# A change to a kernel

A Trainium2 kernel in raw Bass. Each change is traced through the code before it is run; then its result is given, and at the end why.

## The inputs

The reference program's inputs, by name, type and shape:

~~~text
L0_attn_x: float32 [4, 1024, 256]
L0_attn_norm1_w: float32 [256]
L0_attn_Wx: float32 [256, 256]
L0_attn_Wy: float32 [256, 256]
L0_attn_conv_w: float32 [4, 256]
L0_attn_conv_b: float32 [256]
L0_attn_Wi: float32 [256, 256]
L0_attn_Wa: float32 [256, 256]
L0_attn_lam: float32 [256]
L0_attn_Wo: float32 [256, 256]
L0_attn_norm2_w: float32 [256]
L0_attn_Wg: float32 [256, 1024]
L0_attn_Wu: float32 [256, 1024]
L0_attn_Wd: float32 [1024, 256]
L0_ffn_W1: float32 [256, 1024]
L0_ffn_b1: float32 [1024]
L0_ffn_W2: float32 [1024, 256]
L0_ffn_b2: float32 [256]
~~~

## The kernel

This version passes the check below. Parts that the changes do not touch are left out, as marked.

~~~python
from contextlib import ExitStack
import concourse.bass as bass
from concourse import mybir
FP32 = mybir.dt.float32
FP32R = mybir.dt.float32r
ACT = mybir.ActivationFunctionType
ALU = mybir.AluOpType
P = 128
T = 512
TT = T // P
TAPS = 4
LOOKBACK = TAPS - 1
RMS_EPS = 1e-6
# ... lines 14 to 16 left out
SLOTS = 2
LAG_UP = 10
LAG_DOWN = 11
DMA = 16
def griffin_mlp_kernel(nc, x, norm1_w, Wx, Wy, conv_w, conv_b, Wi, Wa, lam, Wo, norm2_w, Wg, Wu, Wd,
                       W1, b1, W2, b2, out):
    B, S, D = x.shape
    H = Wg.shape[1]
    KD = D // P
    KH = H // P
    PAIRS = TT // 2
    CHUNKS = B * S // T
    UNITS = CHUNKS * KH
    assert S == 2 * T and KD == 2 and 2 * D == T and KH == 8
    x_dram = x.rearrange("b s d -> (b s) d").rearrange("(c t p) d -> c p t d", t=TT, p=P)
    out_dram = out.rearrange("b s d -> (b s) d").rearrange("(c t p) d -> c p t d", t=2, p=P)
    ctx = ExitStack()
    with ctx:
        def sb(name, shape, dt=FP32):
            return ctx.enter_context(nc.sbuf_tensor(name, shape, dt))
        def sem(name):
            return ctx.enter_context(nc.semaphore(name))
        dram = {"x": Wx, "y": Wy, "a": Wa, "i": Wi, "o": Wo, "g": Wg, "u": Wu, "d": Wd, "1": W1, "2": W2}
        w_hi, w_lo = {}, {}
# ... lines 41 to 45 left out
        tT_hi = sb("tT_hi", [P, KD, T], FP32R)
        tT_lo = sb("tT_lo", [P, KD, T], FP32R)
        mT_hi = sb("mT_hi", [P, KD, T], FP32R)
        mT_lo = sb("mT_lo", [P, KD, T], FP32R)
# ... lines 50 to 56 left out
        uT_hi = sb("uT_hi", [P, KD, T], FP32R)
        uT_lo = sb("uT_lo", [P, KD, T], FP32R)
        xs = [sb(f"xs{i}", [P, TT, D]) for i in range(2)]
        h1 = [sb("h1_0", [P, TT, D])]
# ... lines 61 to 66 left out
        normed = sb("normed", [P, TT, D])
        xb = sb("xb", [P, KD, T])
        decay = sb("decay", [P, KD, T])
        inp = sb("inp", [P, KD, T])
# ... lines 71 to 82 left out
        NV = 16 + KH
        vec_rows = sb("vec_rows", [NV, P])
        vecs = sb("vecs", [P, NV])
        ident = sb("ident", [P, P])
        b2_rows = sb("b2_rows", [P, D])
        minus_half = sb("minus_half", [P, TT])
        half_c = sb("half_c", [P, KD])
        sp = sb("sp", [P, 5, KD])
        ss1 = sb("ss1", [P, TT])
        ss2 = sb("ss2", [P, TT])
        rstd1 = sb("rstd1", [P, TT])
        rstd2 = sb("rstd2", [P, TT])
# ... lines 95 to 97 left out
        xv = sb("xv", [P, KD, LOOKBACK + T])
        xtail = sb("xtail", [P, KD, LOOKBACK])
        h_last = sb("h_last", [P, KD])
        psum = [ctx.enter_context(nc.psum_tensor(f"psum{i}", [P, T], FP32)) for i in range(8)]
        GATE, UP, DOWN, SECOND, MIX = 0, 1, 2, 4, 6
# ... lines 103 to 108 left out
        def flat(tensor):
            return tensor[:, :, :].rearrange("p k n -> p (k n)")
        def pair_of(tile, q):
            return tile[:, 2 * q:2 * q + 2, :].rearrange("p t d -> p (t d)")
        def gate_bank(r):
# ... lines 114 to 119 stand in the diff
        b2_loaded = sem("b2_loaded")
        w_loaded = {n: sem(f"w_{n}_loaded") for n in dram}
# ... lines 122 to 126 left out
        vecs_transposed = sem("vecs_transposed")
        vecs_ready = sem("vecs_ready")
        lam_step = sem("lam_step")
# ... lines 130 to 135 stand in the diff
        rms1_rstd = sem("rms1_rstd")
        t_ready = sem("t_ready")
        tT_done = sem("tT_done")
        tT_hi_ready = sem("tT_hi_ready")
        tT_lo_ready = sem("tT_lo_ready")
# ... lines 141 to 143 left out
        xtail_saved = sem("xtail_saved")
        tap_done = sem("tap_done")
        taps_added = sem("taps_added")
        xb_hi_ready = sem("xb_hi_ready")
        xb_lo_ready = sem("xb_lo_ready")
        wa_done = sem("wa_done")
        wi_done = sem("wi_done")
        wy_done = sem("wy_done")
        tanh_a_ready = sem("tanh_a_ready")
        tanh_i_ready = sem("tanh_i_ready")
        a_ready = sem("a_ready")
        a_squared = sem("a_squared")
# ... lines 156 to 161 left out
        gy_ready = sem("gy_ready")
        hy_ready = sem("hy_ready")
        hy_hi_ready = sem("hy_hi_ready")
        hy_lo_ready = sem("hy_lo_ready")
        wo_done = sem("wo_done")
        h1_ready = sem("h1_ready")
        h1_squared = sem("h1_squared")
        rms2_ms = sem("rms2_ms")
        rms2_rstd = sem("rms2_rstd")
        u_ready = sem("u_ready")
        xh_ready = sem("xh_ready")
        uT_done = sem("uT_done")
        uT_hi_ready = sem("uT_hi_ready")
        uT_lo_ready = sem("uT_lo_ready")
# ... lines 176 to 202 left out
        def _(sync):
            def load_x(c):
# ... lines 205 to 210 stand in the diff
                               dram[n].rearrange("(k p) n -> p k n", p=P)).then_inc(w_loaded[n], DMA)
            def store_out(c):
                for q in range(PAIRS):
                    sync.wait_ge(out_ready, 4 * c + 2 * q + 2)
# ... lines 215 to 221 stand in the diff
                               src.rearrange("(k p) -> k p", p=P)).then_inc(vecs_loaded, DMA)
            sync.dma_start(vec_rows[VECS["cw"]:VECS["cw"] + TAPS * KD, :],
                           conv_w.rearrange("t (k p) -> (t k) p", p=P)).then_inc(vecs_loaded, DMA)
# ... lines 225 to 229 left out
            sync.dma_start(b2_rows[:, :], b2.partition_broadcast(P)).then_inc(b2_loaded, DMA)
# ... lines 231 to 237 left out
                store_out(c)
            for i in range(2):
# ... lines 240 to 252 stand in the diff
                nc.tensor.matmul(dst, hi, w_lo[n][:, k, :], start=False, stop=False, skip_group_check=True)
                return nc.tensor.matmul(dst, lo, w_hi[n][:, k, :], start=False, stop=stop, skip_group_check=True)
            def transposed(src, done):
                for f in range(KD):
                    for tt in range(TT):
# ... lines 258 to 263 stand in the diff
                return slice(tt * P, (tt + 1) * P)
            def split_done(*names):
                for n in names:
                    pe.wait_ge(hi_split[n], pieces[n])
                    pe.wait_ge(lo_split[n], pieces[n])
# ... lines 269 to 275 stand in the diff
            def mix_x(c):
# ... lines 277 to 282 stand in the diff
                    pe.wait_ge(x1T_lo_ready, 2 * (c - 2) + 2)
                for m in range(KD):
                    product(psum[bank + m][:, :], "a", m, mT_hi, mT_lo).then_inc(wa_done, 1)
            def mix_input(c, bank=MIX):
                for m in range(KD):
                    if bank == MIX:
                        pe.wait_ge(tanh_a_ready, 2 * c + m + 1)
                    product(psum[bank + m][:, :], "i", m, mT_hi, mT_lo).then_inc(wi_done, 1)
            def mix_y(c, bank=MIX):
                for m in range(KD):
                    if bank == MIX:
                        pe.wait_ge(tanh_i_ready, 2 * c + m + 1)
                    product(psum[bank + m][:, :], "y", m, tT_hi, tT_lo).then_inc(wy_done, 1)
            def mix_out(c, bank=MIX):
                pe.wait_ge(hy_lo_ready, 2 * c + 2)
                for tt in range(TT):
                    for k in range(KD):
                        last = product_by_tokens(half_bank(bank, tt), "o", k, mT_hi[:, k, toks(tt)],
                                                 mT_lo[:, k, toks(tt)], k == 0 and tt % 2 == 0, k == KD - 1)
                    if tt % 2:
# ... lines 303 to 310 stand in the diff
                if c + 2 < CHUNKS:
                    pe.wait_ge(tap_done, 2 * (c + 2) + 2)
                elif c + 1 < CHUNKS:
                    pe.wait_ge(uT_lo_ready, 2 * (c + 1) + 2)
# ... lines 315 to 317 left out
            def gate_up(r):
                c, m = divmod(r, KH)
# ... lines 320 to 329 stand in the diff
                    pe.wait_ge(hid_hi_ready, r - LAG_UP)
                product(up_bank(r)[:, :], "u", m, uT_hi, uT_lo).then_inc(up_done, 1)
            def down(r):
# ... lines 333 to 339 stand in the diff
                    last = product_by_tokens(half_bank(DOWN, tt), "d", m, gu_hi[:, r % SLOTS, toks(tt)],
                                             gu_lo[:, r % SLOTS, toks(tt)], m == 0 and tt % 2 == 0, m == KH - 1)
                last.then_inc(d_done, 1)
# ... lines 343 to 358 left out
            def mlp_down(w):
# ... lines 360 to 365 left out
                for tt in range(TT):
                    last = product_by_tokens(half_bank(second_bank(c), tt), "2", m, hid_hi[:, w % SLOTS, toks(tt)],
                                             hid_lo[:, w % SLOTS, toks(tt)], m == 0 and tt % 2 == 0, m == KH - 1)
                last.then_inc(e_done, 1)
            def units(r):
                return 0 <= r < UNITS
            def round_of(r):
# ... lines 373 to 390 stand in the diff
                    split_done("1", "2")
                if r == UNITS + 2:
                    mlp_down(r - LAG_DOWN)
                if units(r - LAG_UP):
# ... lines 395 to 397 left out
                if mixing and m == 0 and p >= 1:
                    mix_x(n)
                if m == 1 and 1 <= p <= CHUNKS:
# ... lines 401 to 450 stand in the diff
                    last = nc.scalar.activation(flat(decay)[:, tt * D:(tt + 1) * D], xs[c % 2][:, tt, :], ACT.Square,
                                                accum_out=ss1[:, tt:tt + 1])
                last.then_inc(x_squared, 1)
            def split_hi(dst, done, ready, c):
# ... lines 455 to 460 stand in the diff
                    act.wait_ge(hy_ready, 2 * c)
                nc.scalar.activation(xv[:, m, LOOKBACK:LOOKBACK + T], psum[MIX + m][:, :],
# ... lines 463 to 481 stand in the diff
                                         scale=0.5).then_inc(tanh_i_ready, 1)
            def exp_decay(c):
                for m in range(KD):
                    act.wait_ge(tanh_a_ready, 2 * c + m + 1)
                    nc.scalar.activation(decay[:, m, :], decay[:, m, :], ACT.Exp, bias=half_c[:, m:m + 1],
                                         scale=half_c[:, m:m + 1]).then_inc(a_ready, 1)
            def square_decay(c):
                act.wait_ge(xtail_saved, c + 1)
                for m in range(KD):
                    act.wait_ge(a_ready, 2 * c + m + 1)
                    nc.scalar.activation(xv[:, m, 0:T], decay[:, m, :], ACT.Square).then_inc(a_squared, 1)
            def gate_scale(c):
                for m in range(KD):
                    act.wait_ge(gate_room, 2 * c + m + 1)
                    nc.scalar.activation(xv[:, m, 0:T], xv[:, m, 0:T], ACT.Sqrt,
                                         scale=-0.25).then_inc(gate_ready, 1)
            def hy_hi(c):
                for m in range(KD):
                    act.wait_ge(hy_ready, 2 * c + m + 1)
                    nc.scalar.activation(mT_hi[:, m, :], gy[:, m, :], ACT.Copy).then_inc(hy_hi_ready, 1)
            def gelu_y(c, bank=MIX):
                if c >= 1:
                    act.wait_ge(hy_lo_ready, 2 * c)
                for m in range(KD):
                    act.wait_ge(wy_done, 2 * c + m + 1)
# ... lines 507 to 519 stand in the diff
                    act.wait_ge(gu_lo_ready, r - SLOTS + 1)
                nc.scalar.activation(gu_raw[:, r % SLOTS, :], gate_bank(r)[:, :],
                                     ACT.Gelu_apprx_tanh).then_inc(gelu_ready, 1)
            def relu(w):
                m = w % KH
                bank = psum[w % 2] if w + LAG_UP >= UNITS else psum[UP]
# ... lines 526 to 543 left out
            def units(r):
                return 0 <= r < UNITS
            def round_of(r):
                p, m = divmod(r, KH)
                n = p + 1
                mixing = n < CHUNKS
                if mixing and m == 1 and p >= 1:
# ... lines 551 to 574 stand in the diff
                    if m == 2:
                        xb_hi(n)
                    if m == 3:
                        tanh_decay(n)
# ... lines 579 to 590 left out
                if mixing:
                    if m == 0 and p >= 1:
                        conv_start(n, 0)
                    if m == 4 and p >= 1:
                        gate_scale(n)
# ... lines 596 to 633 stand in the diff
                round_of(r)
        @block.vector
        def _(dve):
            def split_lo(dst, hi, hi_ready, ready, c):
                for f in range(KD):
# ... lines 639 to 644 stand in the diff
                    dve.wait_ge(xhead_ready, c + 1)
                    dve.wait_ge(xraw_ready, 2 * c + m + 1)
                    dve.wait_ge(tap_done, 2 * c + m + 1)
                else:
                    dve.wait_ge(taps_added, 6 * c + (step - 1) * KD + m + 1)
                nc.vector.scalar_tensor_tensor(
                    xb[:, m, :], xv[:, m, tap:tap + T], vec("cw", tap * KD + m), xb[:, m, :],
                    ALU.mult, ALU.add).then_inc(taps_added, 1)
# ... lines 653 to 665 stand in the diff
            def gated_input(c):
                for m in range(KD):
                    dve.wait_ge(tanh_i_ready, 2 * c + m + 1)
                    nc.vector.scalar_tensor_tensor(inp[:, m, :], inp[:, m, :], 1.0, xb[:, m, :], ALU.add,
                                                   ALU.mult).then_inc(ix_ready, 1)
            def scan_input(c, m):
                dve.wait_ge(gate_ready, 2 * c + m + 1)
                dve.wait_ge(ix_ready, 2 * c + m + 1)
                nc.vector.tensor_tensor(inp[:, m, :], inp[:, m, :], xv[:, m, 0:T], ALU.mult).then_inc(b_ready, 1)
            def scan(c, m):
                begins = c % 2 == 0
                if not begins:
                    dve.wait_ge(h_saved, 2 * c)
                dve.wait_ge(b_ready, 2 * c + m + 1)
                nc.vector.tensor_tensor_scan(xv[:, m, 0:T], decay[:, m, :], inp[:, m, :],
                                             0.0 if begins else h_last[:, m:m + 1],
                                             ALU.mult, ALU.add).then_inc(h_ready, 1)
# ... lines 683 to 694 left out
            def add_mix(c, q, bank=MIX):
                dve.wait_ge(wo_done, 2 * c + q + 1)
                nc.vector.tensor_tensor(pair_of(h1[c % 2], q), psum[bank + q][:, :], pair_of(xs[c % 2], q),
                                        ALU.add).then_inc(h1_ready, 1)
# ... lines 699 to 735 left out
            def gate_lo(r):
                dve.wait_ge(gu_hi_ready, r + 1)
                nc.vector.tensor_tensor(gu_lo[:, r % SLOTS, :], gu_raw[:, r % SLOTS, :],
                                        gu_hi[:, r % SLOTS, :].bitcast(FP32), ALU.subtract).then_inc(gu_lo_ready, 1)
# ... lines 740 to 743 left out
            def weight_lo(n, norm=None, ks=None):
                for k in range(pieces[n]) if ks is None else ks:
# ... lines 746 to 748 left out
                    if norm:
                        ins = nc.vector.scalar_tensor_tensor(dst, src, vec(norm, k), hi, ALU.mult, ALU.subtract)
                    else:
                        ins = nc.vector.tensor_tensor(dst, src, hi, ALU.subtract)
                    ins.then_inc(lo_split[n], 1)
            def units(r):
                return 0 <= r < UNITS
            def scan_both(c):
                for k in range(KD):
                    scan_input(c, k)
                for k in range(KD):
# ... lines 760 to 793 stand in the diff
                if m == 2 and first:
                    split_lo(x1T_lo, x1T_hi, x1T_hi_ready, x1T_lo_ready, f)
                if m == 2 and p == 1:
                    convolve(n, 2)
# ... lines 798 to 843 left out
            def lam_stepped(ins):
                nonlocal steps
# ... lines 846 to 855 stand in the diff
            lam_stepped(nc.vector.tensor_scalar(z, e, 2.0, None, ALU.add))
            lam_stepped(nc.vector.reciprocal(s, z))
# ... lines 858 to 893 stand in the diff
            for r in range(KH, UNITS + 2 * KH + 5):
# ... lines 895 to 912 stand in the diff
            def head(c):
                if c >= 1:
                    pool.wait_ge(hy_ready, 2 * c)
                if c % 2 == 0:
                    nc.gpsimd.memset(xv[:, :, 0:LOOKBACK], 0.0).then_inc(xhead_ready, 1)
                else:
                    pool.wait_ge(xtail_saved, c)
                    nc.gpsimd.tensor_copy(xv[:, :, 0:LOOKBACK], xtail[:, :, :]).then_inc(xhead_ready, 1)
            def tail(c):
                pool.wait_ge(xhead_ready, c + 1)
                pool.wait_ge(xraw_ready, 2 * c + 2)
# ... lines 924 to 931 stand in the diff
            def add_x_h1(c):
                pool.wait_ge(u_ready, 4 * c + 4)
                for q in range(PAIRS):
                    total = pair_of(h1[c % 2], q)
                    nc.gpsimd.tensor_tensor(total, total, pair_of(xs[c % 2], q), ALU.add).then_inc(xh_ready, 1)
# ... lines 937 to 956 left out
            def weight_hi(n, norm=None, ks=None):
                pool.wait_ge(w_loaded[n], DMA)
                for k in range(pieces[n]) if ks is None else ks:
                    nc.gpsimd.tensor_scalar(piece(flat(w_hi[n]), n, k), piece(raw_of[n], n, k),
                                            vec(norm, k) if norm else 1.0, 0.0,
                                            ALU.mult, ALU.add).then_inc(hi_split[n], 1)
            def round_of(r):
                p, m = divmod(r, KH)
                n, f, s = p + 1, p - 1, p - 2
                mixing, first, second = n < CHUNKS, 0 <= f < CHUNKS, 0 <= s < CHUNKS
                if mixing and p >= 1:
                    if m == 0:
                        head(n)
                    if m == 1:
# ... lines 971 to 976 stand in the diff
                if m == 3 and second:
                    for q in range(PAIRS):
# ... lines 979 to 981 left out
                if mixing:
# ... lines 983 to 986 left out
                    if m == 7:
                        if n + 1 < CHUNKS:
                            norm_t(n + 1)
                        add_x_h1(n)
            nc.gpsimd.memset(ident[:, :], 0.0).then_inc(ident_zero, 1)
            nc.gpsimd.memset(minus_half[:, :], -0.5)
# ... lines 993 to 1014 stand in the diff
                round_of(r)
_INS = ["L0_attn_x", "L0_attn_norm1_w", "L0_attn_Wx", "L0_attn_Wy", "L0_attn_conv_w", "L0_attn_conv_b",
# ... lines 1017 to 1037 left out
~~~

## The check

Each version is built for the chip and then run in the instruction-level simulator with its race detector on. The run must end, and the outputs must be finite and agree with the reference within bounds. A version can fail by a data race, a semaphore race, a deadlock, NaN or inf, wrong values, a read of memory that it has not written, or a refusal by the build. The simulator fills memory that was never written with NaN and refuses most reads of bytes that still belong to an earlier tile.

## Change 1, to the kernel above

~~~diff
--- before.py
+++ after.py
@@ -114,6 +114,12 @@
             return psum[SECOND] if r < KH and r % 2 else psum[GATE]
         def up_bank(r):
             return psum[SECOND + 1] if r < KH and r % 2 else psum[UP]
+        def squares_done(c):
+            return c + 2
+        def half(q):
+            return slice(q * (T // 2), (q + 1) * (T // 2))
+        def pair_bank(bank, q):
+            return psum[bank + q][:, :].rearrange("p (f t) -> p f t", f=KD)
         def second_bank(c):
             return DOWN if c == CHUNKS - 1 else SECOND
         vecs_loaded = sem("vecs_loaded")
@@ -130,6 +136,7 @@
         lam_abs = sem("lam_abs")
         lam_exp = sem("lam_exp")
         x_loaded = [sem(f"x_loaded{i}") for i in range(2)]
+        x0_loaded = [sem(f"x0_loaded{q}") for q in range(PAIRS)]
         out_stored = [sem(f"out_stored{i}") for i in range(2)]
         x_squared = sem("x_squared")
         rms1_ms = sem("rms1_ms")
@@ -205,6 +212,10 @@
                 sync.dma_start(xs[c % 2][:, :, :],
                                x_dram[c:c + 1, :, :, :].rearrange("c p t d -> (c p) t d")
                                ).then_inc(x_loaded[c % 2], DMA)
+            def load_first_x(q):
+                sync.dma_start(xs[0][:, 2 * q:2 * q + 2, :],
+                               x_dram[0:1, :, 2 * q:2 * q + 2, :].rearrange("c p t d -> (c p) t d")
+                               ).then_inc(x0_loaded[q], DMA)
             def load_w(n):
                 kt = dram[n].shape[0] // P
                 sync.dma_start(raw_of[n].rearrange("p (k n) -> p k n", k=kt),
@@ -215,7 +226,8 @@
                     at = c * PAIRS + q
                     sync.dma_start(out_dram[at:at + 1, :, :, :].rearrange("c p t d -> (c p) t d"),
                                    rows[c % 2][:, 2 * q:2 * q + 2, :]).then_inc(out_stored[c % 2], DMA)
-            load_x(0)
+            for q in range(PAIRS):
+                load_first_x(q)
             for src, name, n in ((norm1_w, "n1", KD), (conv_b, "cb", KD), (lam, "lam", KD),
                                  (norm2_w, "n2", KD), (b1, "b1", KH)):
                 sync.dma_start(vec_rows[VECS[name]:VECS[name] + n, :],
@@ -240,13 +252,14 @@
                 sync.wait_ge(out_stored[i], CHUNKS // 2 * PAIRS * DMA)
         @block.tensor
         def _(pe):
+            def product_step(dst, n, m, k, hi, lo):
+                cols = slice(m * P, (m + 1) * P)
+                nc.tensor.matmul(dst, w_hi[n][:, k, cols], hi[:, k, :], start=(k == 0), stop=False)
+                nc.tensor.matmul(dst, w_hi[n][:, k, cols], lo[:, k, :], start=False, stop=False)
+                return nc.tensor.matmul(dst, w_lo[n][:, k, cols], hi[:, k, :], start=False, stop=(k == KD - 1))
             def product(dst, n, m, hi, lo):
-                cols = slice(m * P, (m + 1) * P)
                 for k in range(KD):
-                    nc.tensor.matmul(dst, w_hi[n][:, k, cols], hi[:, k, :], start=(k == 0), stop=False)
-                    nc.tensor.matmul(dst, w_hi[n][:, k, cols], lo[:, k, :], start=False, stop=False)
-                    last = nc.tensor.matmul(dst, w_lo[n][:, k, cols], hi[:, k, :],
-                                            start=False, stop=(k == KD - 1))
+                    last = product_step(dst, n, m, k, hi, lo)
                 return last
             def product_by_tokens(dst, n, k, hi, lo, start, stop):
                 nc.tensor.matmul(dst, hi, w_hi[n][:, k, :], start=start, stop=False, skip_group_check=True)
@@ -258,6 +271,15 @@
                         last = nc.tensor.transpose(psum[MIX + f][:, tt * P:(tt + 1) * P],
                                                    src[:, tt, f * P:(f + 1) * P], ident[:, :])
                     last.then_inc(done, 1)
+            def transposed_by_pairs(src, ready, done, bank, fillers):
+                for q in range(PAIRS):
+                    pe.wait_ge(ready, 2 * q + 2)
+                    for tt in (2 * q, 2 * q + 1):
+                        for f in range(KD):
+                            last = nc.tensor.transpose(pair_bank(bank, q)[:, f, (tt % 2) * P:(tt % 2 + 1) * P],
+                                                       src[:, tt, f * P:(f + 1) * P], ident[:, :])
+                    last.then_inc(done, 1)
+                    keep_running(fillers[q], DOWN)
             def half_bank(bank, tt):
                 return psum[bank + tt // 2][:, (tt % 2) * D:(tt % 2 + 1) * D]
             def toks(tt):
@@ -269,7 +291,7 @@
             def transpose_t(c):
                 if c == 1:
                     pe.wait_ge(tap_done, 2)
-                elif c >= 2:
+                else:
                     pe.wait_ge(uT_lo_ready, 2 * c)
                 pe.wait_ge(t_ready, 4 * c + 4)
                 transposed(normed, tT_done)
@@ -277,6 +299,22 @@
                 pe.wait_ge(tT_lo_ready, 2 * c + 2)
                 for m in range(KD):
                     product(psum[MIX + m][:, :], "x", m, tT_hi, tT_lo).then_inc(wx_done, 1)
+            def first_decay(bank):
+                for k in range(KD):
+                    pe.wait_ge(xb_lo_ready, k + 1)
+                    for m in range(KD):
+                        last = product_step(psum[bank + m][:, :], "a", m, k, mT_hi, mT_lo)
+                        if k == KD - 1:
+                            last.then_inc(wa_done, 1)
+            def first_out(bank):
+                for q in range(PAIRS):
+                    for k in range(KD):
+                        if q == 0:
+                            pe.wait_ge(hy_lo_ready, k + 1)
+                        for tt in (2 * q, 2 * q + 1):
+                            last = product_by_tokens(half_bank(bank, tt), "o", k, mT_hi[:, k, toks(tt)],
+                                                     mT_lo[:, k, toks(tt)], k == 0 and tt % 2 == 0, k == KD - 1)
+                    last.then_inc(wo_done, 1)
             def mix_decay(c, bank=MIX):
                 pe.wait_ge(xb_lo_ready, 2 * c + 2)
                 if c >= 2:
@@ -303,8 +341,6 @@
                         last.then_inc(wo_done, 1)
             def transpose_u(c):
                 pe.wait_ge(u_ready, 4 * c + 4)
-                if c == 0:
-                    pe.wait_ge(tap_done, 4)
                 transposed(normed, uT_done)
             def transpose_x1(c):
                 pe.wait_ge(x1_ready, 4 * c + 4)
@@ -320,10 +356,15 @@
                 if m == 0:
                     pe.wait_ge(uT_lo_ready, 2 * c + 2)
                 if r == 1:
-                    pe.wait_ge(tanh_a_ready, 4)
+                    pe.wait_ge(h1_ready, 2)
                 elif r >= 2:
                     pe.wait_ge(gelu_ready, r - 1 if r < KH else r)
+                if r == 0:
+                    split_done("g")
                 product(gate_bank(r)[:, :], "g", m, uT_hi, uT_lo).then_inc(gate_done, 1)
+                if r == 0:
+                    mix_x(1)
+                    split_done("u")
                 if r >= 2:
                     pe.wait_ge(gu_ready, r - 1 if r < KH else r)
                 if r > LAG_UP:
@@ -333,7 +374,7 @@
                 c, m = divmod(r, KH)
                 pe.wait_ge(gu_lo_ready, r + 1)
                 if r == 0:
-                    pe.wait_ge(tanh_i_ready, 4)
+                    pe.wait_ge(gy_ready, 2 * KD)
                 elif m == 0:
                     pe.wait_ge(s1_ready, 2 * c)
                 for tt in range(TT):
@@ -373,18 +414,30 @@
                 p, m = divmod(r, KH)
                 n = p + 1
                 mixing = n < CHUNKS
+                if r == KH:
+                    down(r - 1)
                 if units(r):
                     gate_up(r)
+                if r == 0:
+                    pe.wait_ge(gy_ready, KD)
+                    mix_y(1, bank=DOWN)
+                if r == 2:
+                    mix_decay(1)
+                    mix_input(1)
+                if r == 6:
+                    mix_out(1)
                 if mixing and m == 0 and p >= 1:
                     transpose_t(n)
                 if mixing and m == 3 and p >= 1:
                     mix_decay(n)
-                if mixing and m == 7:
+                if mixing and m == 7 and p >= 1:
                     transpose_u(n)
                 if r == 1:
                     split_done("d")
-                if units(r - 1):
+                if units(r - 1) and r != KH:
                     down(r - 1)
+                if r == 7:
+                    transpose_u(1)
                 if mixing and m == 3 and p >= 1:
                     mix_input(n)
                 if r == LAG_UP:
@@ -401,50 +454,51 @@
                     transpose_x1(p - 1)
                 if mixing and m == 4 and p >= 1:
                     mix_y(n)
-                if mixing and m == 5:
+                if mixing and m == 5 and p >= 1:
                     mix_out(n)
             def keep_running(times, bank):
                 for _ in range(times):
                     nc.tensor.matmul(psum[bank][:, 0:P], ident[:, :], ident[:, :], start=True, stop=True)
             pe.wait_ge(ident_ready, 1)
+            keep_running(10, SECOND)
+            pe.wait_ge(vecs_loaded, 6 * DMA)
+            nc.tensor.transpose(psum[UP][:, 0:NV], vec_rows[:, :], ident[0:NV, 0:NV]).then_inc(vecs_transposed, 1)
             keep_running(8, SECOND)
-            pe.wait_ge(vecs_loaded, 6 * DMA)
-            nc.tensor.transpose(psum[GATE][:, 0:NV], vec_rows[:, :], ident[0:NV, 0:NV]).then_inc(vecs_transposed, 1)
-            keep_running(14, SECOND)
-            transpose_t(0)
-            keep_running(5, SECOND)
+            transposed_by_pairs(normed, t_ready, tT_done, MIX, (6, 9))
             split_done("x")
             mix_x(0)
+            keep_running(36, SECOND)
+            split_done("a")
+            pe.wait_ge(vecs_ready, 1)
+            first_decay(GATE)
+            split_done("i")
+            mix_input(0, bank=SECOND)
+            transpose_t(1)
             split_done("y")
             mix_y(0, bank=DOWN)
-            transpose_t(1)
-            keep_running(9, SECOND)
-            split_done("a", "i")
-            pe.wait_ge(vecs_ready, 1)
-            mix_decay(0, bank=GATE)
-            mix_input(0, bank=SECOND)
-            mix_x(1)
-            pe.wait_ge(gy_ready, KD)
-            mix_y(1, bank=DOWN)
             pe.wait_ge(tanh_a_ready, KD)
             keep_running(28, GATE)
             split_done("o")
-            mix_out(0, bank=GATE)
             pe.wait_ge(tanh_i_ready, KD)
-            keep_running(24, SECOND)
-            transpose_u(0)
-            mix_decay(1, bank=SECOND)
-            pe.wait_ge(gy_ready, 2 * KD)
-            mix_input(1, bank=DOWN)
-            split_done("g", "u")
+            first_out(SECOND)
+            pe.wait_ge(gy_ready, KD)
+            keep_running(16, DOWN)
+            transposed_by_pairs(normed, u_ready, uT_done, GATE, (6, 10))
+            pe.wait_ge(uT_lo_ready, 2)
             for r in range(ROUNDS):
                 round_of(r)
         @block.scalar
         def _(act):
+            def square_first_x():
+                for q in range(PAIRS):
+                    act.wait_ge(x0_loaded[q], DMA)
+                    for tt in (2 * q, 2 * q + 1):
+                        last = nc.scalar.activation(flat(decay)[:, tt * D:(tt + 1) * D], xs[0][:, tt, :], ACT.Square,
+                                                    accum_out=ss1[:, tt:tt + 1])
+                    last.then_inc(x_squared, 1)
             def square_x(c):
-                act.wait_ge(x_loaded[c % 2], (c // 2 + 1) * DMA)
-                if c >= 1:
-                    act.wait_ge(rms1_ms, c)
+                act.wait_ge(x_loaded[c % 2], (c // 2 + c % 2) * DMA)
+                act.wait_ge(rms1_ms, squares_done(c - 1))
                 if c >= 2:
                     act.wait_ge(h_ready, 2 * c)
                 for tt in range(TT):
@@ -455,6 +509,10 @@
                 for f in range(KD):
                     act.wait_ge(done, 2 * c + f + 1)
                     nc.scalar.activation(dst[:, f, :], psum[MIX + f][:, :], ACT.Copy).then_inc(ready, 1)
+            def split_hi_by_pairs(dst, bank, done, ready):
+                for q in range(PAIRS):
+                    act.wait_ge(done, q + 1)
+                    nc.scalar.activation(dst[:, :, half(q)], pair_bank(bank, q), ACT.Copy).then_inc(ready, 1)
             def conv_start(c, m):
                 act.wait_ge(wx_done, 2 * c + m + 1)
                 if c >= 1:
@@ -463,19 +521,19 @@
                                      ACT.Copy).then_inc(xraw_ready, 1)
                 nc.scalar.activation(xb[:, m, :], psum[MIX + m][:, :], ACT.Identity, bias=vec("cb", m),
                                      scale=vec("cw", LOOKBACK * KD + m)).then_inc(tap_done, 1)
-            def xb_hi(c):
-                for m in range(KD):
+            def xb_hi(c, ms=range(KD)):
+                for m in ms:
                     act.wait_ge(taps_added, 6 * c + 4 + m + 1)
                     nc.scalar.activation(mT_hi[:, m, :], xb[:, m, :], ACT.Copy).then_inc(xb_hi_ready, 1)
             def tanh_decay(c, bank=MIX):
-                act.wait_ge(x_squared, max(c + 1, 2))
+                act.wait_ge(x_squared, squares_done(max(c, 1)))
                 for m in range(KD):
                     act.wait_ge(wa_done, 2 * c + m + 1)
                     nc.scalar.activation(decay[:, m, :], psum[bank + m][:, :], ACT.Tanh,
                                          scale=0.5).then_inc(tanh_a_ready, 1)
             def tanh_input(c, bank=MIX):
                 if c >= 1:
-                    act.wait_ge(h1_squared, c)
+                    act.wait_ge(h1_squared, squares_done(c - 1))
                 for m in range(KD):
                     act.wait_ge(wi_done, 2 * c + m + 1)
                     nc.scalar.activation(inp[:, m, :], psum[bank + m][:, :], ACT.Tanh,
@@ -507,13 +565,26 @@
                     nc.scalar.activation(gy[:, m, :], psum[bank + m][:, :],
                                          ACT.Gelu_apprx_tanh).then_inc(gy_ready, 1)
             def square_h1(c):
-                if c >= 1:
-                    act.wait_ge(rms2_ms, c)
+                act.wait_ge(rms2_ms, squares_done(c - 1))
                 for tt in range(TT):
                     act.wait_ge(h1_ready, 2 * c + tt // 2 + 1)
                     last = nc.scalar.activation(flat(inp)[:, tt * D:(tt + 1) * D], h1[c % 2][:, tt, :], ACT.Square,
                                                 accum_out=ss2[:, tt:tt + 1])
                 last.then_inc(h1_squared, 1)
+            def square_first_h1():
+                for q in range(PAIRS):
+                    act.wait_ge(h1_ready, q + 1)
+                    for tt in (2 * q, 2 * q + 1):
+                        last = nc.scalar.activation(flat(inp)[:, tt * D:(tt + 1) * D], h1[0][:, tt, :], ACT.Square,
+                                                    accum_out=ss2[:, tt:tt + 1])
+                    last.then_inc(h1_squared, 1)
+            def first_norm_u():
+                act.wait_ge(tT_done, 4)
+                for q in range(PAIRS):
+                    act.wait_ge(rms2_rstd, q + 1)
+                    for tt in (2 * q, 2 * q + 1):
+                        nc.scalar.activation(normed[:, tt, :], h1[0][:, tt, :], ACT.Copy,
+                                             scale=rstd2[:, tt:tt + 1]).then_inc(u_ready, 1)
             def gelu_gate(r):
                 act.wait_ge(gate_done, r + 1)
                 if r >= SLOTS:
@@ -551,24 +622,32 @@
                     conv_start(n, 1)
                 if 1 <= p <= CHUNKS and m == 2:
                     split_hi(x1T_hi, x1T_done, x1T_hi_ready, p - 1)
-                if mixing and m == 6:
+                if mixing and m == 6 and p >= 1:
                     square_h1(n)
                 if units(r):
                     gelu_gate(r)
                 if mixing and p == 0:
                     if m == 0:
+                        conv_start(n, 0)
+                        conv_start(n, 1)
+                        gelu_y(n, bank=DOWN)
+                    if m == 1:
+                        weight_hi("2")
+                        xb_hi(n)
+                    if m == 2:
+                        tanh_decay(n)
                         exp_decay(n)
+                        tanh_input(n)
                         square_decay(n)
                         act.preload_act_table(ACT.Gelu_apprx_tanh)
-                    if m == 2:
+                    if m == 3:
                         gate_scale(n)
                         act.preload_act_table(ACT.Gelu_apprx_tanh)
-                    if m == 1:
+                    if m == 5:
+                        hy_hi(n)
+                    if m == 6:
+                        square_h1(n)
                         weight_hi("1")
-                    if m == 3:
-                        weight_hi("2")
-                    if m == 4:
-                        hy_hi(n)
                 if mixing and p >= 1:
                     if m == 0:
                         split_hi(tT_hi, tT_done, tT_hi_ready, n)
@@ -596,38 +675,38 @@
                         act.preload_act_table(ACT.Gelu_apprx_tanh)
                     if m == 6 and n + 1 < CHUNKS:
                         square_x(n + 1)
-            square_x(0)
+            square_first_x()
+            act.wait_ge(vecs_transposed, 1)
+            nc.scalar.activation(vecs[:, :], psum[UP][:, 0:NV], ACT.Copy).then_inc(vecs_ready, 1)
             act.wait_ge(vecs_ready, 1)
             nc.scalar.activation(sp[:, 0, :], vecs[:, VECS["lam"]:VECS["lam"] + KD], ACT.Abs).then_inc(lam_abs, 1)
             act.wait_ge(lam_abs, 1)
             nc.scalar.activation(sp[:, 1, :], sp[:, 0, :], ACT.Exp, scale=-1.0).then_inc(lam_exp, 1)
             weight_hi("x", "n1")
-            split_hi(tT_hi, tT_done, tT_hi_ready, 0)
-            square_x(1)
+            split_hi_by_pairs(tT_hi, MIX, tT_done, tT_hi_ready)
+            weight_hi("y", "n1")
             conv_start(0, 0)
             conv_start(0, 1)
-            gelu_y(0, bank=DOWN)
-            xb_hi(0)
-            split_hi(tT_hi, tT_done, tT_hi_ready, 1)
+            weight_hi("a")
+            xb_hi(0, [0])
+            weight_hi("i")
+            square_x(1)
+            xb_hi(0, [1])
             weight_hi("g", "n2")
             tanh_decay(0, bank=GATE)
-            weight_hi("o")
             act.wait_ge(consts_ready, 1)
             exp_decay(0)
-            square_decay(0)
             tanh_input(0, bank=SECOND)
             gate_scale(0)
             act.preload_act_table(ACT.Gelu_apprx_tanh)
+            gelu_y(0, bank=DOWN)
+            weight_hi("o")
+            hy_hi(0)
+            split_hi(tT_hi, tT_done, tT_hi_ready, 1)
+            square_first_h1()
             weight_hi("u", "n2")
-            hy_hi(0)
-            conv_start(1, 0)
-            conv_start(1, 1)
-            gelu_y(1, bank=DOWN)
-            square_h1(0)
-            xb_hi(1)
-            split_hi(uT_hi, uT_done, uT_hi_ready, 0)
-            tanh_decay(1, bank=SECOND)
-            tanh_input(1, bank=DOWN)
+            first_norm_u()
+            split_hi_by_pairs(uT_hi, GATE, uT_done, uT_hi_ready)
             act.wait_ge(lo_split["g"], pieces["g"])
             act.wait_ge(lo_split["u"], pieces["u"])
             for r in range(ROUNDS):
@@ -639,6 +718,24 @@
                     dve.wait_ge(hi_ready, 2 * c + f + 1)
                     nc.vector.tensor_tensor(dst[:, f, :], psum[MIX + f][:, :], hi[:, f, :].bitcast(FP32),
                                             ALU.subtract).then_inc(ready, 1)
+            def split_lo_by_pairs(dst, hi, bank, hi_ready, ready):
+                for q in range(PAIRS):
+                    dve.wait_ge(hi_ready, q + 1)
+                    nc.vector.tensor_tensor(dst[:, :, half(q)], pair_bank(bank, q), hi[:, :, half(q)].bitcast(FP32),
+                                            ALU.subtract).then_inc(ready, 1)
+            def first_norm_t():
+                for q in range(PAIRS):
+                    dve.wait_ge(rms1_rstd, q + 1)
+                    for tt in (2 * q, 2 * q + 1):
+                        nc.vector.tensor_scalar(normed[:, tt, :], xs[0][:, tt, :], rstd1[:, tt:tt + 1], None,
+                                                ALU.mult).then_inc(t_ready, 1)
+            def squared_decay():
+                dve.wait_ge(xtail_saved, 1)
+                for m in range(KD):
+                    dve.wait_ge(a_ready, m + 1)
+                    nc.vector.tensor_tensor(xv[:, m, 0:T], decay[:, m, :], decay[:, m, :],
+                                            ALU.mult).then_inc(a_squared, 1)
+                    room(0, [m])
             def convolve_half(c, step, m):
                 tap = LOOKBACK - 1 - step
                 if step == 0:
@@ -653,13 +750,13 @@
             def convolve(c, step):
                 for m in range(KD):
                     convolve_half(c, step, m)
-            def xb_lo(c):
-                for m in range(KD):
+            def xb_lo(c, ms=range(KD)):
+                for m in ms:
                     dve.wait_ge(xb_hi_ready, 2 * c + m + 1)
                     nc.vector.tensor_tensor(mT_lo[:, m, :], xb[:, m, :], mT_hi[:, m, :].bitcast(FP32),
                                             ALU.subtract).then_inc(xb_lo_ready, 1)
-            def room(c):
-                for m in range(KD):
+            def room(c, ms=range(KD)):
+                for m in ms:
                     dve.wait_ge(a_squared, 2 * c + m + 1)
                     nc.vector.tensor_scalar(xv[:, m, 0:T], xv[:, m, 0:T], 1.0, -GATE_FLOOR, ALU.subtract,
                                             ALU.min).then_inc(gate_room, 1)
@@ -760,34 +857,42 @@
                     scan(c, k)
             def first_period(r):
                 n = 1
-                if r == 1:
+                if r == 3:
                     room(n)
-                if r == 6:
+                if r == 4:
+                    for k in range(KD):
+                        scan_input(n, k)
+                if r == 7:
                     for q in range(PAIRS):
                         add_mix(n, q)
                 gate_times_up(r)
                 if r == 0:
+                    convolve(n, 0)
+                if r == 1:
+                    convolve(n, 1)
+                if r == 3:
                     gated_input(n)
                 if r == 4:
+                    for k in range(KD):
+                        scan(n, k)
+                gate_lo(r)
+                if r == 1:
+                    convolve(n, 2)
+                    xb_lo(n)
+                if r == 2:
+                    weight_lo("2")
+                if r == 4:
                     gated(n)
+                if r == 5:
                     hy_lo(n)
-                if r == 7:
-                    split_lo(uT_lo, uT_hi, uT_hi_ready, uT_lo_ready, n)
-                gate_lo(r)
-                if r == 2:
-                    weight_lo("1", ks=[0])
-                if r == 3:
-                    scan_both(n)
-                if r == 4:
-                    weight_lo("1", ks=[1])
-                if r == 5:
-                    weight_lo("2", ks=[0])
                 if r == 6:
-                    weight_lo("2", ks=[1])
+                    weight_lo("1")
             def round_of(r):
                 p, m = divmod(r, KH)
                 n, f, s = p + 1, p - 1, p - 2
                 mixing, first, second = n < CHUNKS, 0 <= f < CHUNKS, 0 <= s < CHUNKS
+                if r == KH:
+                    split_lo(uT_lo, uT_hi, uT_hi_ready, uT_lo_ready, 1)
                 if m == 1 and first:
                     normalise(f, 0, 0, x1_ready)
                     normalise(f, 0, 1, x1_ready)
@@ -846,10 +951,9 @@
                 steps += 1
                 ins.then_inc(lam_step, 1)
                 dve.wait_ge(lam_step, steps)
-            dve.wait_ge(vecs_transposed, 1)
-            nc.vector.tensor_copy(vecs[:, :], psum[0][:, 0:NV]).then_inc(vecs_ready, 1)
-            dve.wait_ge(vecs_ready, 1)
+            first_norm_t()
             weight_lo("x", "n1")
+            split_lo_by_pairs(tT_lo, tT_hi, MIX, tT_hi_ready, tT_lo_ready)
             lams = vecs[:, VECS["lam"]:VECS["lam"] + KD]
             e, z, s, poly = (sp[:, i, :] for i in (1, 2, 3, 4))
             dve.wait_ge(lam_exp, 1)
@@ -858,36 +962,36 @@
             lam_stepped(nc.vector.tensor_tensor(s, s, e, ALU.mult))
             lam_stepped(nc.vector.tensor_tensor(z, s, s, ALU.mult))
             lam_stepped(nc.vector.tensor_scalar(poly, z, 1.0 / 17.0, None, ALU.mult))
-            for odd in range(15, 1, -2):
+            for odd in range(15, 5, -2):
+                lam_stepped(nc.vector.scalar_tensor_tensor(poly, poly, 1.0 / odd, z, ALU.add, ALU.mult))
+            for step in range(LOOKBACK):
+                convolve_half(0, step, 0)
+            convolve_half(0, 0, 1)
+            weight_lo("a")
+            xb_lo(0, [0])
+            convolve_half(0, 1, 1)
+            convolve_half(0, 2, 1)
+            weight_lo("i")
+            xb_lo(0, [1])
+            for odd in range(5, 1, -2):
                 lam_stepped(nc.vector.scalar_tensor_tensor(poly, poly, 1.0 / odd, z, ALU.add, ALU.mult))
             lam_stepped(nc.vector.scalar_tensor_tensor(poly, poly, 1.0, s, ALU.add, ALU.mult))
             lam_stepped(nc.vector.tensor_scalar(z, lams, 0.0, -0.5 * C_CONST, ALU.max, ALU.mult))
             nc.vector.scalar_tensor_tensor(half_c[:, :], poly, -C_CONST, z, ALU.mult,
                                            ALU.add).then_inc(consts_ready, 1)
-            split_lo(tT_lo, tT_hi, tT_hi_ready, tT_lo_ready, 0)
             weight_lo("y", "n1")
-            weight_lo("a")
-            weight_lo("i")
-            for step in range(LOOKBACK):
-                convolve(0, step)
-            xb_lo(0)
-            split_lo(tT_lo, tT_hi, tT_hi_ready, tT_lo_ready, 1)
-            weight_lo("g", "n2")
-            weight_lo("o")
-            room(0)
+            squared_decay()
             gated_input(0)
             scan_both(0)
+            weight_lo("o")
             gated(0)
             hy_lo(0)
+            for q in range(PAIRS):
+                add_mix(0, q, bank=SECOND)
+            weight_lo("g", "n2")
+            split_lo(tT_lo, tT_hi, tT_hi_ready, tT_lo_ready, 1)
+            split_lo_by_pairs(uT_lo, uT_hi, GATE, uT_hi_ready, uT_lo_ready)
             weight_lo("u", "n2")
-            convolve_half(1, 0, 0)
-            add_mix(0, 0, bank=GATE)
-            convolve_half(1, 0, 1)
-            add_mix(0, 1, bank=GATE)
-            convolve(1, 1)
-            convolve(1, 2)
-            xb_lo(1)
-            split_lo(uT_lo, uT_hi, uT_hi_ready, uT_lo_ready, 0)
             weight_lo("d")
             for r in range(KH):
                 first_period(r)
@@ -895,18 +999,27 @@
                 round_of(r)
         @block.gpsimd
         def _(pool):
+            def first_rms(ss, squared, ms_done, rstd, rstd_ready):
+                for q in range(PAIRS):
+                    tiles = slice(2 * q, 2 * q + 2)
+                    pool.wait_ge(squared, q + 1)
+                    nc.gpsimd.tensor_scalar(rstd[:, tiles], ss[:, tiles], 1.0 / D, RMS_EPS, ALU.mult,
+                                            ALU.add).then_inc(ms_done, 1)
+                    pool.wait_ge(ms_done, q + 1)
+                    nc.gpsimd.tensor_tensor(rstd[:, tiles], rstd[:, tiles], minus_half[:, tiles],
+                                            ALU.pow).then_inc(rstd_ready, 1)
             def rms(c, ss, squared, ms_done, rstd, rstd_ready):
-                pool.wait_ge(squared, c + 1)
+                pool.wait_ge(squared, squares_done(c))
                 nc.gpsimd.tensor_scalar(rstd[:, :], ss[:, :], 1.0 / D, RMS_EPS, ALU.mult,
                                         ALU.add).then_inc(ms_done, 1)
-                pool.wait_ge(ms_done, c + 1)
+                pool.wait_ge(ms_done, squares_done(c))
                 nc.gpsimd.tensor_tensor(rstd[:, :], rstd[:, :], minus_half[:, :], ALU.pow).then_inc(rstd_ready, 1)
             def norm_t(c):
                 if c == 1:
                     pool.wait_ge(tT_done, 2)
                 elif c >= 2:
                     pool.wait_ge(uT_done, 2 * c)
-                pool.wait_ge(rms1_rstd, c + 1)
+                pool.wait_ge(rms1_rstd, squares_done(c))
                 for tt in range(TT):
                     nc.gpsimd.tensor_scalar(normed[:, tt, :], xs[c % 2][:, tt, :], rstd1[:, tt:tt + 1], 0.0,
                                             ALU.mult, ALU.add).then_inc(t_ready, 1)
@@ -924,8 +1037,8 @@
                 nc.gpsimd.tensor_copy(xtail[:, :, :], xv[:, :, T:T + LOOKBACK]).then_inc(xtail_saved, 1)
             def norm_u(c):
                 rms(c, ss2, h1_squared, rms2_ms, rstd2, rms2_rstd)
-                pool.wait_ge(tT_done, 2 * max(c, 1) + 2)
-                pool.wait_ge(rms2_rstd, c + 1)
+                pool.wait_ge(tT_done, 2 * c + 2)
+                pool.wait_ge(rms2_rstd, squares_done(c))
                 for tt in range(TT):
                     nc.gpsimd.tensor_scalar(normed[:, tt, :], h1[c % 2][:, tt, :], rstd2[:, tt:tt + 1], 0.0,
                                             ALU.mult, ALU.add).then_inc(u_ready, 1)
@@ -971,6 +1084,8 @@
                         tail(n)
                 if r < UNITS:
                     gate_hi(r)
+                if r == 2:
+                    add_x_h1(0)
                 if m == 0 and first:
                     for q in range(PAIRS):
                         ln_scale(f, 0, q)
@@ -993,22 +1108,16 @@
             pool.wait_ge(ident_zero, 1)
             nc.gpsimd.affine_select(out=ident[:, :], in_=ident[:, :], compare_op=ALU.not_equal, fill=1.0,
                                     base=0, pattern=[[-1, P]], channel_multiplier=1).then_inc(ident_ready, 1)
-            rms(0, ss1, x_squared, rms1_ms, rstd1, rms1_rstd)
-            norm_t(0)
             head(0)
-            pool.wait_ge(vecs_ready, 1)
-            weight_hi("y", "n1")
-            weight_hi("a")
-            weight_hi("i")
+            first_rms(ss1, x_squared, rms1_ms, rstd1, rms1_rstd)
+            pool.wait_ge(t_ready, 4)
             rms(1, ss1, x_squared, rms1_ms, rstd1, rms1_rstd)
             norm_t(1)
             tail(0)
-            pool.wait_ge(xb_lo_ready, KD)
+            head(1)
+            first_rms(ss2, h1_squared, rms2_ms, rstd2, rms2_rstd)
             weight_hi("d")
-            head(1)
             tail(1)
-            norm_u(0)
-            add_x_h1(0)
             pool.wait_ge(b2_loaded, DMA)
             pool.wait_ge(lo_split["u"], pieces["u"])
             for r in range(CHUNKS * KH + 2 * KH + 5):
~~~

### Trace

**Step 1. Inventory.**
- Helpers: `squares_done(c)` = c+2, `half`, and `pair_bank` (a bank viewed as [P, 2, 256]).
- Sync: `x0_loaded[q]` and `load_first_x` split chunk 0's load into two DMAs to `xs[0]`.
- PE helpers: `product_step`, `transposed_by_pairs`, `first_decay`, `first_out`. `transpose_t`, `transpose_u`, `gate_up` and `down` get new waits (`h1_ready`, `gy_ready`).
- PE rounds: chunk 1's mixing moves into rounds 0 to 7, and `down(7)` and `transpose_u(1)` move.
- PE start: the vector transpose goes to bank 1; pair transposes use banks 6/7 then 0/1; decay uses 0/1, input 4/5, y 2/3, out 4/5.
- ACT: `square_first_x`, `split_hi_by_pairs`, `square_first_h1`, `first_norm_u`, the `vecs` copy, partial `xb_hi`, and more weight splits.
- DVE: `first_norm_t`, `split_lo_by_pairs`, `squared_decay`, partial `xb_lo` and `room`, a new `first_period`, and a start sequence with the convolution of chunk 0 reordered by half `m`.
- Pool: `first_rms`, shifted counts in `rms`, `norm_t`, `norm_u`, a shorter start, and `add_x_h1(0)` at round 2.

**Step 2. First x load and squares.** `square_first_x` waits `x0_loaded[q]` at 16, one DMA per semaphore, and increments `x_squared` to 1 and 2. `first_rms` waits q+1, so 1 then 2, and raises `rms1_ms` to 1 and 2. `square_x(1)` waits `x_loaded[1]` at (0+1)·16 and `rms1_ms` at `squares_done(0)` = 2. For c=2 the load wait is (1+0)·16, right for a slot whose first load no longer counts; for c=3 it is 32. `rms(1)` waits `x_squared` at 3. The counts agree.

**Step 3. Does `rms(1)` overwrite `rstd1` while DVE still reads it?** `first_norm_t` makes four `t_ready` increments, and Pool has `pool.wait_ge(t_ready, 4)` before `rms(1)`. `norm_t(1)` then waits `tT_done` at 2 before writing `normed`. Pool's increments of `t_ready` therefore follow DVE's four, so PE's waits at 2, 4 and 8 each have one meaning. This is ordered.

**Step 4. Pair transposes.** For q=0, PE waits `t_ready` 2 and writes four [P,128] blocks into bank 6; for q=1, it waits 4 and writes bank 7. ACT copies bank 6+q after `tT_done` q+1 into `tT_hi[:, :, half(q)]`, [P,2,256] on both sides. DVE reads the same bank only after `tT_hi_ready` q+1. The filler matmuls use bank 2. The Trainium skill's PSUM page states that two engines collide on one bank and quadrant; here ACT and DVE on one bank are sequenced by the semaphore. `mix_x(0)` waits `tT_lo_ready` at 2 before rewriting banks 6 and 7, so no reader remains.

**Step 5. Vectors.** PE writes bank 1, ACT waits `vecs_transposed` and copies to `vecs`, incrementing `vecs_ready`. PE waits `vecs_ready` before `first_decay(GATE)` touches bank 1. DVE's use of `lams` follows `lam_exp`, which ACT raises after its own wait on `vecs_ready`. The waits inside `weight_lo` are in left-out lines.

**Step 6. DVE's start, by hand, with KD=2 and LOOKBACK=3.** After five polynomial steps (15, 13, 11, 9, 7) the code runs:
`for step in range(LOOKBACK): convolve_half(0, step, 0)`, then `convolve_half(0, 0, 1)`.

Inside `convolve_half`, step 0 waits `xhead_ready`, `xraw_ready` and `tap_done`. Any other step has
`dve.wait_ge(taps_added, 6 * c + (step - 1) * KD + m + 1)`,
and each call ends with `.then_inc(taps_added, 1)`.

Does that formula fit the new order? It numbers the calls as step-major: (0,0), (0,1), (1,0), (1,1), (2,0), (2,1).
- Step 0, m=0: `xhead_ready` ≥ 1 from `head(0)`, `xraw_ready` ≥ 1 and `tap_done` ≥ 1 from `conv_start(0, 0)`. It runs, and `taps_added` = 1.
- Step 1, m=0: it waits 0 + 0·2 + 0 + 1 = 1. It runs, and `taps_added` = 2.
- Step 2, m=0: it waits 0 + 1·2 + 0 + 1 = 3. The count is 2.

**Step 7. Can anything else supply the third increment?** The only `.then_inc(taps_added, 1)` printed is in `convolve_half`, called by DVE alone. The next call that would provide it is `convolve_half(0, 0, 1)`, which stands behind the blocked instruction on the same in-order queue. The consumer agrees with six increments per chunk: `xb_hi` waits `6 * c + 4 + m + 1`, that is 5 and 6 for chunk 0. An additional incrementer would upset that numbering. So DVE waits for 3 for ever.

**Step 8. A second cycle behind it.** Suppose the first wait were met. Before `xb_lo(0, [0])`, DVE has made calls (0,0), (1,0), (2,0), (0,1), four increments. `xb_lo(0, [0])` waits `xb_hi_ready` at 1, and ACT's `xb_hi(0, [0])` waits `taps_added` at 5. The fifth comes from `convolve_half(0, 1, 1)`, which stands after `xb_lo(0, [0])`. ACT and DVE would wait on each other here as well. The changed order was not matched in either formula.

**Step 9. Consequences of the block.** `xb_lo_ready` never reaches 1, so PE stops in `first_decay`; ACT stops at `xb_hi(0, [0])`; Pool ends up waiting for later results such as `h1_squared`. No output is stored.

**Step 10. Remaining places, briefly.** `first_decay` interleaves banks 0 and 1, one accumulation group per bank, with `start` only at k=0; this is sound. `a_squared` is raised by DVE for chunk 0 and by ACT for chunk 1. ACT's `square_decay(1)` waits `xtail_saved` 2, which follows `head(1)` and its wait on `hy_ready` 2, after DVE's increments. `u_ready` passes from ACT to Pool, separated by `h1_squared` at 3. `first_out` waits `hy_lo_ready` 1 then 2, and reuses banks 4/5 after `tanh_i_ready` at KD. No earlier fault shows.

**Step 11. Weighing.** The wait on `taps_added` ≥ 3 with only two increments reachable is certain on every schedule, since DVE alone decides it. The loads, pair transposes and squares before it are ordered. The forecast is a hang early in the start sequence.

Verdict before the run: it deadlocks (chance of passing: 2 in 100).

### Result

The version deadlocked.

~~~text
DeadlockException: Deadlock detected!
simulate(): machine quiescent with 10 timeline(s) still parked — deadlock:
  Core 0: DVE waits for an instruction of its own.
  Core 0: DVE is stuck at I-5401 (TensorScalarPtr, kernel.py:747): taps_added (Sem158) is 2 and must be >= 3. DVE I-5401 (TensorScalarPtr, kernel.py:747) would add 1, but DVE is stuck at it; 45 more instructions would add to it.
  Core 0: PE is stuck at I-220 (EventSemaphore, just before kernel.py:257): w_a_lo_split (Sem124) is 0 and must be >= 1. DVE I-5407 (TensorTensor, kernel.py:849) would add 1, but comes 3 instructions after I-5401, where DVE is stuck.
  Core 0: PL is stuck at I-6855 (TensorScalarPtr, kernel.py:1013): x_squared (Sem146) is 2 and must be >= 3. ACT I-4279 (Activation, kernel.py:505) would add 1, but comes 6 instructions after I-4271, where ACT is stuck; 6 more instructions would add to it.
  Core 0: SP is stuck at I-73 (DMACopy, kernel.py:212): xh_ready (Sem184) is 0 and must be >= 2. PL I-6894 (TensorTensor, kernel.py:1049) would add 1, but comes 24 instructions after I-6855, where PL is stuck; 15 more instructions would add to it.
  Core 0: ACT is stuck at I-4271 (Activation, kernel.py:527
~~~

## Trying a fix

Steps 6 and 8 found it: DVE's I-5401 is `convolve_half(0, 2, 0)`, with `taps_added` 2 against 3, and `xb_hi(0, [0])` wants 5. Chunk 0 needs counts by half. Likely next: `weight_lo("1")` waits for `weight_hi("1")`, stuck behind `square_h1(1)`, which needs DVE's later `add_mix`.

~~~diff
--- before.py
+++ after.py
@@ -115,4 +115,6 @@
         def up_bank(r):
             return psum[SECOND + 1] if r < KH and r % 2 else psum[UP]
+        def taps_count(c, step, m):
+            return LOOKBACK * m + step + 1 if c == 0 else LOOKBACK * KD * c + step * KD + m + 1
         def squares_done(c):
             return c + 2
@@ -524,5 +526,5 @@
             def xb_hi(c, ms=range(KD)):
                 for m in ms:
-                    act.wait_ge(taps_added, 6 * c + 4 + m + 1)
+                    act.wait_ge(taps_added, taps_count(c, LOOKBACK - 1, m))
                     nc.scalar.activation(mT_hi[:, m, :], xb[:, m, :], ACT.Copy).then_inc(xb_hi_ready, 1)
             def tanh_decay(c, bank=MIX):
@@ -647,6 +649,6 @@
                         hy_hi(n)
                     if m == 6:
+                        weight_hi("1")
                         square_h1(n)
-                        weight_hi("1")
                 if mixing and p >= 1:
                     if m == 0:
@@ -744,5 +746,5 @@
                     dve.wait_ge(tap_done, 2 * c + m + 1)
                 else:
-                    dve.wait_ge(taps_added, 6 * c + (step - 1) * KD + m + 1)
+                    dve.wait_ge(taps_added, taps_count(c, step - 1, m))
                 nc.vector.scalar_tensor_tensor(
                     xb[:, m, :], xv[:, m, tap:tap + T], vec("cw", tap * KD + m), xb[:, m, :],
~~~

Chunk 0 now waits for 1 and 2 in half 0, 4 and 5 in half 1; `xb_hi` waits for 3 and 6. Later chunks keep their step-major counts. Moving `weight_hi("1")` ahead of `square_h1(n)` lets DVE leave round 6 and reach `add_mix`. The risk lies in left-out lines: raw weight buffers loaded in an order that the new splits do not match, or a race that the early hang hid. Chance of passing: 77 in 100.

The patched version passed the check.

The run confirms that the patched version ends without a race and with values in bounds; it was not run on a chip. The `taps_count` hunks cure the fault and keep the order by halves. The swap of `weight_hi("1")` and `square_h1(n)` was not tested alone, and its need rests on a wait in left-out lines of `weight_lo`. It gives up `square_h1(1)` starting before that split; by the printed order, moving `weight_lo("1")` behind `add_mix` would break that cycle too (not run).

## Why change 1 failed

An increment on completion cannot meet its own instruction's wait, and an in-order queue cannot reach one that stands behind it. This comes from the code and the message. The Trainium skill's page on debugging hangs lists unsatisfiable semaphore waits as a cause, and its PSUM page calls the VectorE queue strict FIFO, so a chip would hang too (not run).

Before the change, `convolve(0, step)` ran both halves of each step, which is the order that the formula numbers.

The trace in hindsight. Step 6 decided it, and step 7 holds: it asks what else could supply the third increment, and the next call, `convolve_half(0, 0, 1)`, stands behind the blocked one. The message adds that the blocked instruction would itself be the first to add it.

False in step 1: `transpose_t` and `transpose_u` "get new waits"; `transpose_u` loses its wait on `tap_done`, and `transpose_t` only turns `elif c >= 2` into `else`. This does not touch the verdict.

False in step 9: "PE stops in `first_decay`"; PE waits for `w_a_lo_split` >= 1, which is `split_done("a")` before it. Also "waiting for later results such as `h1_squared`"; Pool waits for `x_squared` >= 3, in `rms(1)`.

Step 8's second cycle recounts correctly (fifth increment needed, four made) but was not reached on DVE. The patched version lacks it, since `xb_hi` for half 0 waits 3.

Step 10's "No earlier fault shows" leaves a later order unexamined. In the failing version ACT's `weight_hi("1")` follows `square_h1(1)`, which waits for `h1_ready` 3 from `add_mix` in DVE's round 7, while DVE's `weight_lo("1")` stands in round 6. If the left-out wait in `weight_lo` is on that split, as is likely, this is a further cycle, which the patch removes. The pass, in the simulator only, clears the patched order and does not show that the failing one would have hung there.

To carry over. When calls that share one counting semaphore are reordered, list the increments in the new issue order and recompute every wait formula, the producer's own and the consumer's, against that list.
